# A change to a kernel

A Trainium2 kernel in Tile. Each change is traced through the code before it is run; then its result is given, and at the end why.

## The inputs

From the reference program:

~~~python
kernel_name = 'mk_sandwich_d1_jaxref_r4_36db59'
~~~

The reference program's inputs, by name, type and shape:

~~~text
L0_attn_x: float32 [8, 512, 512]
L0_attn_W_dkv: float32 [512, 128]
L0_attn_b_dkv: float32 [128]
L0_attn_W_dq: float32 [512, 128]
L0_attn_b_dq: float32 [128]
L0_attn_W_uk: float32 [128, 0]
L0_attn_b_uk: float32 [0]
L0_attn_W_uv: float32 [128, 512]
L0_attn_b_uv: float32 [512]
L0_attn_W_uq: float32 [128, 0]
L0_attn_b_uq: float32 [0]
L0_attn_W_qr: float32 [128, 512]
L0_attn_b_qr: float32 [512]
L0_attn_W_kr: float32 [512, 512]
L0_attn_b_kr: float32 [512]
L0_attn_W_o: float32 [512, 512]
L0_attn_b_o: float32 [512]
L0_ffn_SU_ug: float32 [512]
L0_ffn_SU_dp: float32 [2048]
L0_ffn_Wscale_ug: float32 [4096]
L0_ffn_Wscale_dp: float32 [512]
L0_ffn_W_up: float32 [2048, 512]
L0_ffn_W_gate: float32 [2048, 512]
L0_ffn_W_down: float32 [512, 2048]
~~~

## The kernel

This version passes the check below. Parts that the changes do not touch are left out, as marked.

~~~python
import math
from contextlib import ExitStack
import concourse.bass as bass
import concourse.tile as tile
from concourse import mybir
from concourse.bass import ds, ts
from concourse.masks import make_identity
from concourse._compat import with_exitstack
F32 = mybir.dt.float32
BF16 = mybir.dt.bfloat16
I32 = mybir.dt.int32
AF = mybir.ActivationFunctionType
ALU = mybir.AluOpType
AX = mybir.AxisListType
P = 128
NB, S, D = 8, 512, 512
DH, GH = 32, 4
NK = D // P
NT = S // P
INTER = 2048
NI = INTER // P
EPS = 1e-5
QSCALE = 1.0 / math.sqrt(DH)
C_BDKV, C_BDQ, C_BKR, C_BQR = 0, 1, 2, 6
# ... lines 25 to 45 left out
):
    nc = tc.nc
    PSUM = bass.MemoryType.PSUM
    const = ctx.enter_context(tc.tile_pool(name="const", bufs=1))
    stat = ctx.enter_context(tc.tile_pool(name="stat", bufs=12))
    dram = ctx.enter_context(tc.tile_pool(name="x1", bufs=1, space=bass.MemoryType.DRAM))
    x1d = [dram.tile([S, D], F32, name=f"x1d{b}", tag=f"x1d{b}") for b in range(NB)]
# ... lines 53 to 59 left out
    wsdp_bc = const.tile([P, D], F32, name="wsdp_bc")
    su = const.tile([P, NK, 1], F32, name="su")
    wsu = const.tile([P, NI], F32, name="wsu")
    bqs = const.tile([P, NK], F32, name="bqs")
    def scales():
        nc.vector.tensor_scalar_mul(bqs, pv[:, C_BQR : C_BQR + NK], QSCALE)
        nc.vector.tensor_scalar_mul(su[:, :, 0], pv[:, C_SU : C_SU + NK], 1.0 / math.sqrt(D))
# ... lines 67 to 70 left out
    qkv = ctx.enter_context(tc.tile_pool(name="a_qkv", bufs=2))
    xpool = ctx.enter_context(tc.tile_pool(name="a_x", bufs=1))
    xt_p = ctx.enter_context(tc.tile_pool(name="a_xt", bufs=2))
    def bn(dst, src, name):
        st = stat.tile([P, 6], F32, tag="st", name=f"st_{name}")
        nc.vector.bn_stats(out=st, in_=src)
        nc.vector.bn_aggr(out=dst, in_=st)
# ... lines 78 to 91 left out
    NP = NB // 2
# ... lines 93 to 97 left out
    wdd = dram.tile([P, NI * D], F32, name="wdd", tag="wdd")
    def room_of(u, name):
        pool, tag = (xpool, "x") if u % 3 == 0 else (xt_p, "xT")
        return pool.tile([P, NT, D], F32, tag=tag, name=name).rearrange("p t d -> p (t d)")
    def load_unit(p, i, what):
        t = room_of(units.index((p, i, what)), f"w_{p}_{i}_{what}")
        w = t.rearrange("p (s k m) -> p s k m", k=2, m=P)
        wt[p, i, what] = w
        for h in range(2):
            nc.sync.dma_start(
                out=w[:, 2 * h : 2 * h + 2].rearrange("p s k m -> p (s k) m"),
                in_=wsrc[what][:, ts(i + h * NH, P)].rearrange("(k p) m -> p k m", p=P),
# ... lines 110 to 116 left out
    rows = [(b, t) for b in range(NB) for t in range(NT)]
    room = {}
    xrow, xflat, xb = {}, {}, {}
    def in_load(j):
        b, t = rows[j]
        xrow[j] = room["xin"](f"xin_{b}_{t}")
        nc.sync.dma_start(out=xrow[j], in_=x1d[b][ts(t, P), :])
# ... lines 124 to 127 left out
    def in_shift(j):
        xr_, mv, rs = xrow[j]
        xrow[j] = xr_, rs, shift_of(mv, rs, 1, f"f{j}")
    def in_norm(j):
        xr_, rs, sh = xrow[j]
        nc.scalar.activation(xr_, xr_, AF.Identity, bias=sh[:, 0:1], scale=rs[:, 0:1])
        xrow[j] = xr_
    def in_step(j, had, n):
        if had:
            in_had(j)
            if j + 2 < n:
                in_shift(j + 2)
            return
        in_flip(j)
        if j + 3 < n:
            in_load(j + 3)
        if j + 1 < n:
            in_norm(j + 1)
        if j + 2 < n:
            in_stats(j + 2)
    def in_flip(j):
        ps = room["bank"](f"fxt_{j}").rearrange("p (k q) -> p k q", k=NK)
        for k in range(NK):
            nc.tensor.transpose(ps[:, k, :], xrow[j][:, ts(k, P)], ident)
        xflat[j] = room["flat"](f"xflat_{j}")
        nc.vector.tensor_mul(xflat[j], ps, su.to_broadcast([P, NK, P]))
    def in_had(j):
        b, t = rows[j]
        if t == 0:
            if b < 4:
                xb[b] = qkv.tile([P, NK, S], F32, tag=("kT", "qT")[b % 2], name=f"xb_{b}")
            else:
                xb[b] = home[b - 4] if b < 6 else xb[b - 6]
        ps = room["bank"](f"fxh_{j}").rearrange("p (k q) -> p k q", k=NK)
        nc.tensor.matmul(ps, lhsT=h128, rhs=xflat[j], start=True, stop=True)
# ... lines 163 to 169 left out
        d = xb[b][:, :, ts(t, P)]
# ... lines 171 to 173 left out
    def operand(p, k):
# ... lines 175 to 179 left out
        if p == 0 and k < 2:
            home.append(qkv.tile([P, NT, D], F32, tag="v", name=f"T{k + 1}"))
        if p == 0:
            o[f"T{k + 1}"] = home[k % 2][:, 2 * (k // 2) : 2 * (k // 2) + 2]
        else:
            b, half = [(0, 0), (0, 1), (1, 1), (1, 0)][k]
            o[f"T{k + 1}"] = xb[2 * p - 2 + b][:, 2 * half : 2 * half + 2]
        a, b = [(b12, b11), (b22, o.get("T1")), (b22, b12), (b21, o.get("T2"))][k]
        nc.vector.tensor_sub(o[f"T{k + 1}"], a, b)
    with ExitStack() as actx:
        wa = actx.enter_context(tc.tile_pool(name="wa", bufs=1))
        row = actx.enter_context(tc.tile_pool(name="a_row", bufs=4))
        cproj = actx.enter_context(tc.tile_pool(name="a_c", bufs=1))
        rp = actx.enter_context(tc.tile_pool(name="a_rope", bufs=3))
        pp = actx.enter_context(tc.tile_pool(name="a_p", bufs=1))
        fo = actx.enter_context(tc.tile_pool(name="a_fold", bufs=1))
        op = actx.enter_context(tc.tile_pool(name="a_o", bufs=2))
        sm = actx.enter_context(tc.tile_pool(name="a_sm", bufs=2))
        ps_s = actx.enter_context(tc.tile_pool(name="ps_s", bufs=3, space=PSUM))
        ps_o = actx.enter_context(tc.tile_pool(name="ps_o", bufs=1, space=PSUM))
        ps_f = actx.enter_context(tc.tile_pool(name="ps_f", bufs=1, space=PSUM))
        rdram = actx.enter_context(
            tc.tile_pool(name="rd", bufs=2, space=bass.MemoryType.DRAM)
        )
        actx.enter_context(tc.manual_schedule())
        xs, xr = {}, {}
        def load_x(b, by=1):
            xs[b] = xpool.tile([P, NT, D], F32, tag="x", name=f"x{b}")
            xv = x[b].rearrange("(c p) d -> p c d", p=P)
            for c in range(0, NT, by):
                nc.sync.dma_start(out=xs[b][:, c : c + by, :], in_=xv[:, c : c + by, :])
        def load_row(b, t):
            if b < NB - 1:
                xr[b, t] = row.tile([P, D], F32, tag="xr", name=f"xr_{b}_{t}", bufs=2)
            else:
                xr[b, t] = fo.tile(
                    [P, D], F32, tag="wwza"[t], name=f"xr_{b}_{t}", bufs=2 - t // 2
                )
            nc.sync.dma_start(out=xr[b, t], in_=x[b, ts(t, P), :])
        nc.vector.memset(wsdp_bc, 1.0)
        busy = ps_f.tile([P, S], F32, tag="f", name="busy")
        def keep_busy(n):
            for _ in range(n):
                nc.tensor.matmul(
                    busy[:, 0:P], lhsT=wsdp_bc[:, 0:P], rhs=wsdp_bc[:, P : 2 * P], start=True, stop=True
                )
        load_x(0)
        keep_busy(11)
        wdkv_sb = wa.tile([P, NK, P], F32, name="wdkv_sb")
        wdq_sb = wa.tile([P, NK, P], F32, name="wdq_sb")
        wkr_sb = wa.tile([P, NK, D], F32, name="wkr_sb")
        wuv_sb = wa.tile([P, D], F32, name="wuv_sb")
        wqr_sb = wa.tile([P, D], F32, name="wqr_sb")
        wo_sb = wa.tile([P, NK, D], F32, name="wo_sb")
        cs = wa.tile([P, 2, S], F32, name="cs")
        nc.sync.dma_start(out=wkr_sb, in_=wkr.rearrange("(k p) m -> p k m", p=P))
        nc.sync.dma_start(out=wdq_sb, in_=wdq.rearrange("(k p) m -> p k m", p=P))
        nc.sync.dma_start(out=wqr_sb, in_=wqr)
        nc.sync.dma_start(out=cs, in_=rope)
        ident_b = wa.tile([P, P], BF16, name="ident_b")
        ones_b = wa.tile([P, P], BF16, name="ones_b")
        ones_f = wa.tile([P, DH], F32, name="ones_f")
        bo3 = wa.tile([P, D], BF16, name="bo3")
        parts = []
        for i in range(2):
            parts.append(wa.tile([P, NT, GH, DH], BF16, name=f"parts{i}"))
        swap = [(i + DH // 2) % DH for i in range(DH)]
        xn, xT, cT, qT, kT, vv = {}, {}, {}, {}, {}, {}
        end = []
        def bank(wide, name):
            if wide or end:
                return ps_s.tile([P, 2, S], F32, tag="s", name=name)[:, 0, :]
            return ps_f.tile([P, S], F32, tag="f", name=name)
        made, small = [], []
        def out_bias_in():
            lin = row.tile([P, S], F32, tag="y", name="bo_in")
            nc.sync.dma_start(out=lin, in_=b_o.partition_broadcast(P))
# ... lines 257 to 262 left out
            made.append((lin, rep, repv))
        def out_bias():
            lin, rep, repv = made.pop()
            ps = bank(False, "ps_bo")
            for k in range(NK):
                nc.tensor.matmul(
                    ps, lhsT=repv[:, k, :], rhs=wo_sb[:, k, :], start=(k == 0), stop=(k == NK - 1)
                )
            nc.scalar.copy(rep, ps)
            small.append(lambda: nc.vector.tensor_add(lin, rep, lin))
            hi = row.tile([P, S], F32, tag="y", name="bo_hi")
            def upper_row():
                nc.vector.tensor_single_scalar(
                    hi.bitcast(I32), lin.bitcast(I32), -65536, op=ALU.bitwise_and
                )
            def keep(src, r):
                if r == 0:
                    nc.vector.tensor_scalar_mul(bo3, src, ident[:, 0:1])
                else:
                    nc.vector.scalar_tensor_tensor(
                        bo3, src, ident[:, r : r + 1], bo3, ALU.mult, ALU.add
                    )
            for r in range(2):
                small.append(upper_row)
                small.append(lambda r=r: keep(hi, r))
                small.append(lambda: nc.vector.tensor_sub(lin, lin, hi))
            small.append(lambda: keep(lin, 2))
        stats = {}
        def x_stats(b, t):
            if t == 0:
                stats[b] = stat.tile([P, NT, 2], F32, tag="mvx", name=f"mvx_{b}")
            bn(stats[b][:, t, :], xs[b][:, t, :], f"x{b}_{t}")
            if t == NT - 1:
                stats[b] = stats[b], inverse_std(stats[b], NT, f"x{b}")
# ... lines 297 to 299 left out
        def x_norm(b, t):
            rs, sh = stats[b]
            xn[b, t] = row.tile([P, D], F32, tag="xn", name=f"xn_{b}_{t}", bufs=3)
            nc.scalar.activation(
                xn[b, t], xs[b][:, t, :], AF.Identity, bias=sh[:, t : t + 1], scale=rs[:, t : t + 1]
            )
        def x_flip(b, t, wide=False):
            if t == 0:
                xT[b] = xt_p.tile([P, NK, S], F32, tag="xT", name=f"xT_{b}")
            ps = bank(wide, f"xt_{b}_{t}").rearrange("p (k q) -> p k q", k=NK)
            for k in range(NK):
                nc.tensor.transpose(ps[:, k, :], xn[b, t][:, ts(k, P)], ident)
            def leave():
                nc.scalar.copy(xT[b][:, :, ts(t, P)], ps)
            if wide:
                return leave
            leave()
        def compress(b, what, wide=False):
            w, col = {"ckv": (wdkv_sb, C_BDKV), "cq": (wdq_sb, C_BDQ)}[what]
            ps = bank(wide, f"ps_{what}_{b}")
            for k in range(NK):
                nc.tensor.matmul(
                    ps, lhsT=w[:, k, :], rhs=xT[b][:, k, :], start=(k == 0), stop=(k == NK - 1)
                )
            c = cproj.tile([P, S], F32, tag=what, name=f"{what}_{b}")
            nc.scalar.activation(c, ps, AF.Identity, bias=pv[:, col : col + 1])
            cT[b, what] = c
        def rotate(dst, ps, bias, scale, name, first=None, second=None):
            lin = rp.tile([P, S], F32, tag="lin", name=f"lin_{name}")
            nc.scalar.activation(lin, ps, AF.Identity, bias=bias, scale=scale)
            rotation(dst, lin, name, first, second)
        def rotation(dst, lin, name, first=None, second=None):
            def rest():
                rot = rp.tile([P, S], F32, tag="rot", name=f"rot_{name}", bufs=2)
                nc.vector.stream_shuffle(rot, lin, swap)
                (first or nc.gpsimd).tensor_mul(lin, lin, cs[:, 0, :])
                (second or nc.gpsimd).tensor_mul(rot, rot, cs[:, 1, :])
# ... lines 337 to 345 stand in the diff
            ps = bank(wide, f"ps_k_{b}_{g}")
            for k in range(NK):
                nc.tensor.matmul(
                    ps,
                    lhsT=wkr_sb[:, k, ts(g, P)],
                    rhs=xT[b][:, k, :],
                    start=(k == 0),
                    stop=(k == NK - 1),
                )
            rotate(
                kT[b][:, g, :], ps, pv[:, C_BKR + g : C_BKR + g + 1], 1.0, f"k{b}_{g}",
            )
        def query(b, g, wide=False):
            if g == 0:
                qT[b] = qkv.tile([P, NK, S], F32, tag="qT", name=f"qT_{b}")
            ps = bank(wide, f"ps_q_{b}_{g}")
            nc.tensor.matmul(
                ps, lhsT=wqr_sb[:, ts(g, P)], rhs=cT[b, "cq"], start=True, stop=True
            )
            rotate(
                qT[b][:, g, :], ps, bqs[:, g : g + 1], QSCALE, f"q{b}_{g}",
                *([nc.vector] * 2 if wide and b == g == 0 else []),
            )
        def value(b, t, wide=False):
            if t == 0:
                vv[b] = qkv.tile([P, NT, D], F32, tag="v", name=f"v_{b}")
            ps = bank(wide, f"ps_v_{b}_{t}")
            nc.tensor.matmul(
                ps, lhsT=cT[b, "ckv"][:, ts(t, P)], rhs=wuv_sb, start=True, stop=True
            )
            nc.scalar.copy(vv[b][:, t, :], ps)
        NF = D // 16
        folds = []
        def fold_load(n):
            w = fo.tile([P, NI, NF], F32, tag="w", name=f"fw_{n}", bufs=2)
            nc.sync.dma_start(
                out=w, in_=w_downT[:, ts(n, NF)].rearrange("(c p) m -> p c m", p=P)
            )
            folds.append((n, w))
        def fold(wide=False):
            n, w = folds.pop(0)
            ps = bank(wide, f"fd_{n}").rearrange("p (c m) -> p c m", c=NI)
            nc.tensor.matmul(ps, lhsT=h128, rhs=w, start=True, stop=True)
            z = fo.tile([P, NI, NF], F32, tag="z", name=f"fz_{n}")
            nc.scalar.copy(z, ps)
            fold_levels(n, w, z)
        def fold_levels(n, w, z):
            a = fo.tile([P, NI, NF], F32, tag="a", name=f"fa_{n}")
            def level(src, dst, h):
                sv = src.rearrange("p (a t b) n -> p a t (b n)", t=2, b=h)
                dv = dst.rearrange("p (a t b) n -> p a t (b n)", t=2, b=h)
                nc.vector.tensor_add(dv[:, :, 0, :], sv[:, :, 0, :], sv[:, :, 1, :])
                nc.vector.tensor_sub(dv[:, :, 1, :], sv[:, :, 0, :], sv[:, :, 1, :])
            def keep():
                nc.sync.dma_start(
                    out=wdd.rearrange("p (c m) -> p c m", c=NI)[:, :, ts(n, NF)], in_=w
                )
            levels.extend(
                [
                    lambda: level(z, a, 1),
                    lambda: level(a, z, 2),
                    lambda: level(z, a, 4),
                    lambda: level(a, w, 8),
                    keep,
                ]
            )
        levels = []
        HC = S // 2
        split_in_two = {}
        def half(h, ps, fn, b, what):
            cols = ts(h, HC)
            if fn is fold:
                n, w = folds[0]
                if h == 0:
                    split_in_two["z"] = fo.tile([P, NI, NF], F32, tag="z", name=f"fz_{n}")
                z = split_in_two["z"]
                blocks = ts(h, NI // 2)
                pv_ = ps.rearrange("p (c m) -> p c m", m=NF)
                nc.tensor.matmul(pv_, lhsT=h128, rhs=w[:, blocks, :], start=True, stop=True)
                def leave():
                    nc.scalar.copy(z[:, blocks, :], pv_)
                    if h == 1:
                        folds.pop(0)
                        fold_levels(n, w, z)
                return leave
            if fn is value:
                if what == h == 0:
                    vv[b] = qkv.tile([P, NT, D], F32, tag="v", name=f"v_{b}")
                nc.tensor.matmul(
# ... lines 435 to 440 stand in the diff
                w, bias = wkr_sb[:, :, ts(what, P)], pv[:, C_BKR + what : C_BKR + what + 1]
                if h == 0:
                    split_in_two["k"] = rp.tile([P, S], F32, tag="lin", name=f"lin_k{b}_{what}")
                dst = split_in_two["k"]
            else:
                w, col = {"ckv": (wdkv_sb, C_BDKV), "cq": (wdq_sb, C_BDQ)}[what]
                bias = pv[:, col : col + 1]
                if h == 0:
                    cT[b, what] = cproj.tile([P, S], F32, tag=what, name=f"{what}_{b}")
                dst = cT[b, what]
            for k in range(NK):
                nc.tensor.matmul(
                    ps, lhsT=w[:, k, :], rhs=xT[b][:, k, cols], start=k == 0, stop=k == NK - 1
                )
            def leave():
                nc.scalar.activation(dst[:, cols], ps, AF.Identity, bias=bias)
                if fn is key and h == 1:
                    rotation(kT[b][:, what, :], dst, f"k{b}_{what}")
            return leave
        brow, nms, pt, o_ps, o_sb, rec = {}, {}, {}, {}, {}, {}
        NG = NB * NK
        def row_max(n, qc):
            b, g = divmod(n, NK)
            if qc == 0:
                nms[n] = sm.tile([P, NT, GH], F32, tag="nm", name=f"nm_{n}")
            sp = [
                ps_s.tile([P, 2, S], F32, tag="s", name=f"s_{n}_{qc}_{h}") for h in range(2)
            ]
            for j in range(GH):
                rows = slice(j * DH, (j + 1) * DH)
                nc.tensor.matmul(
                    sp[j // 2][:, j % 2, :],
                    lhsT=qT[b][rows, g, ts(qc, P)],
# ... lines 474 to 495 left out
        def scores_t(n, c):
# ... lines 497 to 509 left out
            for j in range(GH):
                rows = slice(j * DH, (j + 1) * DH)
                nc.tensor.matmul(
                    sp[j // 2][:, j % 2, :],
                    lhsT=kT[b][rows, g, ts(c, P)],
                    rhs=qT[b][rows, g, :],
# ... lines 516 to 518 left out
            def weight(h):
                pt[n, c, h] = pp.tile(
                    [P, 2, S], F32, tag=f"p{c % 2}{h}", name=f"p_{n}_{c}_{h}", bufs=3 - c % 2
# ... lines 522 to 577 left out
        def divide(n):
            b, g = divmod(n, NK)
            if g == 0:
                oT[b] = op.tile([P, NK, S], F32, tag="oT", name=f"oT_{b}", bufs=1)
            nc.vector.tensor_mul(oT[b][:, g, :], o_sb[n], rec[n])
        def out_part(ps, b, qc, k):
            if k == 0:
                nc.tensor.matmul(ps, lhsT=ones_b, rhs=bo3, start=True, stop=False)
            nc.tensor.matmul(
                ps,
                lhsT=oT[b][:, k, ts(qc, P)],
# ... lines 589 to 592 left out
        def out_copy(ps, b, qc):
            ys[b, qc] = row.tile([P, D], F32, tag="y", name=f"y_{b}_{qc}")
            nc.scalar.copy(ys[b, qc], ps)
        def out_proj(b, qc):
            ps = bank(False, f"ps_y_{b}_{qc}")
# ... lines 598 to 600 left out
        def out_stats(b, qc):
# ... lines 602 to 604 left out
            if b < NB - 1:
# ... lines 606 to 609 left out
        def residual(b, qc):
            y, rs, sh = ys.pop((b, qc))
            nc.scalar.activation(y, y, AF.Identity, bias=sh[:, 0:1], scale=rs[:, 0:1])
            nc.gpsimd.tensor_add(y, xr[b, qc], y)
            ys[b, qc] = y
        def store(b, qc):
            nc.sync.dma_start(out=x1d[b][ts(qc, P), :], in_=ys.pop((b, qc)))
# ... lines 617 to 622 left out
        for t in range(NT):
            mv0.append(stat.tile([P, NT, 2], F32, tag="mvx", name=f"mvx_0_{t}"))
            bn(mv0[t][:, 0, :], xs[0][:, t, :], f"x0_{t}")
            norm0.append(inverse_std(mv0[t], 1, f"x0_{t}"))
# ... lines 627 to 630 left out
        for t in range(NT):
            xn[0, t] = row.tile([P, D], F32, tag="xn", name=f"xn_0_{t}", bufs=3)
            rs, sh = norm0[t]
            nc.scalar.activation(
                xn[0, t], xs[0][:, t, :], AF.Identity, bias=sh[:, 0:1], scale=rs[:, 0:1]
# ... lines 636 to 638 left out
            leaves.append(x_flip(0, t, True))
# ... lines 640 to 642 left out
        load_x(1, NT)
# ... lines 644 to 651 left out
        nc.vector.tensor_copy(ident_b, ident)
        for m in parts:
            nc.vector.memset(m, 0.0)
        key(0, 0, True)
        turn()
        compress(0, "cq", True)
        for t in range(NT - 1):
            x_stats(1, t)
        query(0, 0, True)
        turn()
        x_stats(1, NT - 1)
        key(0, 1, True)
        query(0, 1, True)
        turn()
        row_max(0, 0)
        row_max(0, 1)
        compress(0, "ckv", True)
        x_shift(1)
        row_max(0, 2)
        value(0, 0)
        value(0, 1, True)
        row_max(0, 3)
        for t in range(3):
            x_norm(1, t)
        key(0, 2)
        split(0)
        turn()
        row_max(1, 0)
        bias_rows(0)
        query(0, 2)
# ... lines 682 to 753 stand in the diff
        room["flat"] = lambda name: rp.tile([P, S], F32, tag="lin", name=name).rearrange(
            "p (k q) -> p k q", k=NK
        )
        room["a"] = room["flat"]
        room["z"] = lambda name: rp.tile([P, S], F32, tag="rot", name=name, bufs=2).rearrange(
            "p (k q) -> p k q", k=NK
        )
        room["bank"] = lambda name: bank(False, name)
# ... lines 762 to 771 stand in the diff
            if b > 0 and i - 2 in OUT:
                out_shift(b - 1, OUT[i - 2])
# ... lines 774 to 785 stand in the diff
            if b == NB - 1 and i == NK * NT - AHEAD + 1:
                end.append(True)
            second = scores_t(n, c)
# ... lines 789 to 802 stand in the diff
                bias_rows(n + 1)
                second()
            if c == 1 and n < NG - 1 or c == 3 and n < NG - 2:
                add_up(n, c)
            if n > NG - NK:
                if c == 1:
# ... lines 809 to 816 stand in the diff
            if u < NG * NT:
                row_max(*divmod(u, NT))
# ... lines 819 to 833 stand in the diff
            if b == NB - 2 and i == 8:
                for j in range(3):
                    in_load(j)
            elif b == NB - 2 and i == 11:
                in_stats(0)
                in_stats(1)
            elif b == NB - 2 and i == 13:
                in_shift(0)
                in_shift(1)
            elif b == NB - 2 and i == 14:
                in_norm(0)
            elif b == NB - 1 and 2 <= i < 5:
                load_unit(*units[i - 2])
            elif b == NB - 1 and 12 <= i:
# ... lines 848 to 856 stand in the diff
        weighed(NG - 1)
        b = NB - 1
        last = [
            ps_s.tile([P, 2, S], F32, tag="s", name=f"ps_y_{b}_{h}") for h in range(2)
        ]
        last = [last[qc // 2][:, qc % 2, :] for qc in range(NT)]
        while levels:
            levels.pop(0)()
        in_had(6)
        for k in range(NK):
            if k == 1:
                in_flip(7)
            elif k == 2:
                in_had(7)
                divide(NG - 2)
                sums(NG - 1, APART[NG - 1])
                divide(NG - 1)
            for qc in range(NT):
                out_part(last[qc], b, qc, k)
        for k in range(4):
            operand(0, k)
        for qc in range(NT):
            out_copy(last[qc], b, qc)
            out_stats(b, qc)
        for qc in range(NT):
            out_shift(b, qc)
        for qc in range(NT):
            y, rs, sh = ys.pop((b, qc))
            nc.vector.tensor_scalar(y, y, rs[:, 0:1], sh[:, 0:1], ALU.mult, ALU.add)
            nc.gpsimd.tensor_add(y, xr[b, qc], y)
            nc.gpsimd.dma_start(out=x1d[b][ts(qc, P), :], in_=y)
    fctx = ctx.enter_context(ExitStack())
    fctx.enter_context(tc.manual_schedule())
    fw = fctx.enter_context(tc.tile_pool(name="fw", bufs=1, reuse_waits="tile"))
    fs = fctx.enter_context(tc.tile_pool(name="fs", bufs=1, reuse_waits="tile"))
    ps_y = fctx.enter_context(tc.tile_pool(name="ps_y", bufs=1, space=PSUM, reuse_waits="tile"))
    ps_u = fctx.enter_context(tc.tile_pool(name="ps_u", bufs=4, space=PSUM, reuse_waits="tile"))
    def ubank(name):
        return ps_u.tile([P, S], F32, tag="u", name=name)
    room["xin"] = lambda name: fw.tile([P, D], F32, tag="xin", name=name, bufs=3)
# ... lines 897 to 903 left out
    def tt_tile(name):
        return fs.tile([P, 7 * P], F32, tag="tt", name=name, bufs=8)
    def pr_tile(name):
        return fs.tile([P, 2, S], F32, tag="pr", name=name, bufs=6)
# ... lines 908 to 959 left out
    psy0 = [ps_y.tile([P, D], F32, tag=f"y{t}", name=f"psy_0_{t}") for t in range(NT)]
# ... lines 961 to 963 left out
    wd_order = [f for b in range(NB - 1) for f in order_of(b)]
    wds = []
    def wd_load():
        if len(wds) < len(wd_order):
            t = fw.tile([P, D], F32, tag="wd", name=f"wd_{len(wds)}", bufs=3)
            nc.sync.dma_start(out=t, in_=wdd[:, ts(wd_order[len(wds)], D)])
            wds.append(t)
    wd_last = []
    def wd_load_last():
        n = len(wd_last)
        if n % 4 == 0:
            pool, tag = [(qkv, "kT"), (qkv, "qT"), (xt_p, "xT"), (xt_p, "xT")][n // 4]
            wd_home.append(
                xb[2 + n // 4] if n < 8 else pool.tile([P, NT, D], F32, tag=tag, name=f"wdl_{n // 4}")
            )
        wd_last.append(wd_home[-1][:, n % 4])
        nc.sync.dma_start(out=wd_last[n], in_=wdd[:, ts(order_of(NB - 1)[n], D)])
# ... lines 981 to 984 left out
    room["bank"] = ubank
    def product(p, i, what, n):
        w, rhs = wt[p, i, what], ops[p][OPERAND[n]]
        ps = ubank(f"{what}{n}_{p}_{i}")
# ... lines 989 to 994 left out
    def deep(p, i, n, gate, up, copied, place):
# ... lines 996 to 1000 left out
        def small(m):
# ... lines 1002 to 1004 left out
        if not inner:
            inner.extend(
                fs.tile([P, 2, HS], F32, tag="sig", name=f"inner{k}", bufs=4) for k in range(4)
            )
        turn = stream.index((p, i, n)) % 3
        m1, u2, m5, u3 = inner[0][:, 0], inner[0][:, 1], inner[1 + turn][:, 0], inner[1 + turn][:, 1]
        nc.scalar.copy(m1, small(1))
        nc.vector.tensor_add(gate[:, :HS], small(2), m1)
        place(1)
        nc.vector.tensor_add(u2, small(6), m1)
        nc.scalar.copy(m5, small(5))
        copied()
        place(2)
        nc.vector.tensor_add(u3, small(7), u2)
        nc.gpsimd.tensor_add(up[:, HS:], u3, m5)
        nc.vector.tensor_add(gate[:, HS:], small(3), u2)
        nc.gpsimd.tensor_add(gate[:, HS:], gate[:, HS:], m5)
        place(3)
        nc.vector.tensor_add(up[:, :HS], small(4), u3)
    gs = {}
    waiting = {b: [] for b in range(NB)}
# ... lines 1026 to 1029 left out
    def scale(b, f, c, s):
# ... lines 1031 to 1033 left out
        waiting[b].append((f, g, home, now[0]))
    def activate(s, c, f):
        nc.scalar.activation(s, c, AF.Silu, scale=pv[:, C_WSG + f : C_WSG + f + 1])
    def seven(p, i, what, filler, middle, hook):
        def use(c, b, half):
            f = i + half * NH
            if what == "g":
                gs[b, f] = fs.tile([P, S], F32, tag="sig", name=f"s_{b}_{f}", bufs=4)
                activate(gs[b, f], c, f)
            else:
                scale(b, f, c, gs.pop((b, f)))
# ... lines 1045 to 1073 left out
    def down_parts():
        b = turn_of[0]
        if b == NB - 1 or not waiting[b] or waiting[b][0][3] >= now[0]:
            return []
        f, g, home, _ = waiting[b].pop(0)
# ... lines 1079 to 1083 left out
        def part(t):
            if len(ys_) == t:
                ys_.append(ps_y.tile([P, D], F32, tag=f"y{t}", name=f"psy_{b}_{t}"))
            nc.tensor.matmul(
                ys_[t], lhsT=g[:, ts(t, P)], rhs=w, start=n == 0, stop=n == NI - 1
# ... lines 1089 to 1091 left out
            if t == NT - 1:
                free.append(home)
# ... lines 1094 to 1102 left out
    def finish(b, t, ps):
        if t == 0:
            fy[b] = fs.tile([P, NT, D], F32, tag="fy", name=f"fy_{b}")
# ... lines 1106 to 1109 left out
        mv = stat.tile([P, NT, 2], F32, tag="mvo", name=f"mvo_{b}", bufs=2)
        r, sr = [], []
        def residuals(t):
            for t in (t, t + 1):
                r.append(fs.tile([P, D], F32, tag=f"xres{t % 2}", name=f"xres_{b}_{t}"))
                nc.sync.dma_start(out=r[t], in_=x1d[b][ts(t, P), :])
        def norms(t):
            bn(mv[:, t, :], y[:, t], f"o{b}_{t}")
            if t == NT - 1:
                sr.append(inverse_std(mv, NT, f"o{b}"))
                residuals(0)
        def shift():
            sr.append(shift_of(mv, sr[0], NT, f"o{b}"))
        def close(t):
            rs, sh = sr
            nc.scalar.activation(
                y[:, t], y[:, t], AF.Identity, bias=sh[:, t : t + 1], scale=rs[:, t : t + 1]
            )
            nc.gpsimd.tensor_add(y[:, t], r[t], y[:, t])
            nc.sync.dma_start(out=out[b, ts(t, P), :], in_=y[:, t])
            if t == 1:
                residuals(2)
        for t in range(NT):
            ends.append(("vector", lambda t=t: norms(t)))
        ends.append(("vector", shift))
        for t in range(NT):
            ends.append(("scalar", lambda t=t: close(t)))
    def proceed(by=None):
        if ends and by in (None, ends[0][0]):
# ... lines 1139 to 1145 left out
    def prepare(p, i, n, at):
# ... lines 1147 to 1164 left out
        for kind in todo.get((i, n, at), ()):
            make(q, *kind)
    def make(q, kind, *which):
        if kind == "ops":
            ops[q] = {"B11": xb[2 * q][:, 0:2], "B21": xb[2 * q][:, 2:4], "B22": xb[2 * q + 1][:, 2:4]}
        elif kind == "tt":
            n, *k = which
            for k in k or range(3):
                deep_operand(q, n, k)
        elif kind == "T":
            operand(q, *which)
        else:
            deep_last(q, *which)
# ... lines 1178 to 1180 left out
    def pair(p, i, inputs):
        bA, bB = 2 * p, 2 * p + 1
        before = dict(rest_of)
# ... lines 1184 to 1189 left out
        def end(c, b, f):
            scale(b, f, c[:, 1], c[:, 0])
        def copied(n):
            if n in (1, 2, 6) and before:
                silu(*before[{1: "c22", 2: "c12", 6: "c21"}[n]])
            elif n == 5:
                silu(pr[2], bA, i)
            elif n in (7, 4):
                proceed("scalar")
            for fn in after.pop((n, 0), ()):
                fn()
        def place(n, at):
            if at in PARTS[n]:
                part()
            key = n, at
            if late and key in ((1, 2), (2, 2), (2, 3)):
                late.pop(0)()
            elif before and key in ((2, 2), (6, 3), (5, 1)):
                end(*before[{2: "c22", 6: "c12", 5: "c21"}[n]])
            elif key in ((6, 1), (6, 2)) and i > 0:
                nc.vector.tensor_add(pr[2][:, at - 1], pr[2][:, at - 1], pr[1][:, at - 1])
            elif key == (7, 1):
                end(pr[2], bA, i)
            elif key in ((1, 2), (7, 2), (4, 2)):
                proceed("vector")
            for fn in after.pop(key, ()):
                fn()
            prepare(p, i, n, at)
        after = {}
# ... lines 1219 to 1231 left out
        for n in ORDER:
            now[0] += 1
            q = stream.index((p, i, n))
# ... lines 1235 to 1245 left out
            pr[n] = new.get(n, new[1])
            deep(
                p, i, n, pr[n][:, 0], pr[n][:, 1], lambda n=n: copied(n), lambda at, n=n: place(n, at)
# ... lines 1249 to 1251 left out
            elif n == 6:
                add(6, 6, 1)
            elif n == 5:
                add(5, 5, 6)
            elif n == 7:
                add(6, 6, 7)
                add(7, 7, 5)
            elif n == 3:
                add(3, 3, 5)
            elif n == 4:
# ... lines 1262 to 1265 left out
    first = 2 * NT
    for _ in range(3):
        wd_load()
    for u, (p, i, what) in enumerate(units):
# ... lines 1270 to 1283 left out
        def middle():
            while steps:
                in_step(*steps.pop(0))
# ... lines 1287 to 1289 left out
        def hook(n):
            if sums and n != 1:
                sums.pop(0)()
            if u == 2 and n in (1, 2):
                in_stats(first + n - 1)
# ... lines 1295 to 1304 left out
            if n == 5 and len(steps) > 1:
                in_step(*steps.pop(0))
# ... lines 1307 to 1309 left out
        if u == 2:
            in_shift(first)
            in_shift(first + 1)
            in_norm(first)
        down()
    for p in range(1, NP):
        for i in range(NH):
            inputs = []
            if p + 1 < NP:
                for s in range(CUTS[i], CUTS[i + 1]):
                    inputs.append((2 * NT * (p + 1) + s // 2, s % 2, len(rows)))
# ... lines 1321 to 1324 left out
    for _ in range(8):
# ... lines 1326 to 1328 left out
    for k, (c, b, f) in rest_of.items():
        scale(b, f, c[:, 1], c[:, 0])
    b = NB - 1
    blocks = [g for _, g, _, _ in waiting[b]]
    assert order_of(b) == [f for f, _, _, _ in waiting[b]]
    def down_rows(ps, t, lo, hi):
        for n in range(lo, hi):
            nc.tensor.matmul(
                ps, lhsT=blocks[n][:, ts(t, P)], rhs=wd_last[n], start=n == 0, stop=n == NI - 1
            )
    def end_rows(ps, t, eng):
# ... lines 1340 to 1345 left out
        nc.scalar.activation(y, y, AF.Identity, bias=sh[:, 0:1], scale=rs[:, 0:1])
        eng.tensor_add(y, rest[t], y)
        nc.sync.dma_start(out=out[b, ts(t, P), :], in_=y)
# ... lines 1349 to 1351 left out
    ps = ubank("psz_0")
# ... lines 1353 to 1359 left out
    for t in range(NT):
        rest.append(fs.tile([P, D], F32, tag="sig", name=f"xres_{b}_{t}", bufs=4))
        nc.sync.dma_start(out=rest[t], in_=x1d[b][ts(t, P), :])
# ... lines 1363 to 1367 left out
        ps = following
# ... lines 1369 to 1384 left out
def kernel(**inputs):
# ... lines 1386 to 1389 left out
    at = lambda n: a["L0_attn_" + n]
    ff = lambda n: a["L0_ffn_" + n]
    packed = [at("b_dkv"), at("b_dq"), at("b_kr"), at("b_qr"), ff("SU_ug"), ff("SU_dp"), ff("Wscale_ug"), at("b_uv")]
    given = {
        "x": at("x"),
        "wdkv": at("W_dkv"),
        "wdq": at("W_dq"),
        "wkr": at("W_kr"),
        "wuv": at("W_uv"),
        "wqr": at("W_qr"),
        "wo": at("W_o"),
        "b_o": at("b_o"),
# ... lines 1402 to 1411 left out
    for name, v in given.items():
        v = np.ascontiguousarray(v)
        arrays[f"in_{name}"] = v
        args.append(
            nc.dram_tensor(f"in_{name}", v.shape, mybir.dt.from_np(v.dtype), kind="ExternalInput").ap()
        )
    args.append(nc.dram_tensor("out_0", (NB, S, D), F32, kind="ExternalOutput").ap())
# ... lines 1419 to 1422 left out
~~~

## The check

Each version is built for the chip and then run in the instruction-level simulator with its race detector on. The run must end, and the outputs must be finite and agree with the reference within bounds. A version can fail by a data race, a semaphore race, a deadlock, NaN or inf, wrong values, a read of memory that it has not written, or a refusal by the build. The simulator fills memory that was never written with NaN and refuses most reads of bytes that still belong to an earlier tile. Tile gives a tile its slot at its first write; tiles of one tag take their slots in the order in which the code first writes them, while other ready work may be reordered; a deadlock over slots is found when the kernel is built. The race detector takes semaphore waits and drains, with what follows from them, as order. Queue order serves between TensorE's matmuls and transposes, except in the row-tile case below; on another engine it does not order a compute instruction's write after an earlier compute instruction's read, whatever the distance. It also counts as data races, when nothing orders them, two engines on one PSUM bank and 32-partition quadrant, reads included; two matmuls from different row tiles of one tiling mode into one bank and quadrant; and two Pool instructions in which different Q7 cores both read or both write the same 16 partitions, the cores being counted from each operand's start partition. A wait on an engine's compute instruction covers its earlier compute instructions. Most reads of SBUF or PSUM bytes last written under another tensor's name are refused, padding included.

## Change 1, to the kernel above

~~~diff
--- before.py
+++ after.py
@@ -337,9 +337,11 @@
                 (first or nc.gpsimd).tensor_add(dst, lin, rot)
             turns.append(rest)
         turns = []
-        def turn():
+        def turn(one=False):
             while turns:
                 turns.pop(0)()
+                if one:
+                    return
         def key(b, g, wide=False):
             if g == 0:
                 kT[b] = qkv.tile([P, NK, S], F32, tag="kT", name=f"kT_{b}")
@@ -435,6 +437,22 @@
                     ps, lhsT=cT[b, "ckv"][:, ts(what, P)], rhs=wuv_sb[:, cols], start=True, stop=True
                 )
                 return lambda: nc.scalar.copy(vv[b][:, what, cols], ps)
+            if fn is query:
+                if what == h == 0:
+                    qT[b] = qkv.tile([P, NK, S], F32, tag="qT", name=f"qT_{b}")
+                if h == 0:
+                    split_in_two["q"] = rp.tile([P, S], F32, tag="lin", name=f"lin_q{b}_{what}")
+                dst = split_in_two["q"]
+                nc.tensor.matmul(
+                    ps, lhsT=wqr_sb[:, ts(what, P)], rhs=cT[b, "cq"][:, cols], start=True, stop=True
+                )
+                def leave():
+                    nc.scalar.activation(
+                        dst[:, cols], ps, AF.Identity, bias=bqs[:, what : what + 1], scale=QSCALE
+                    )
+                    if h == 1:
+                        rotation(qT[b][:, what, :], dst, f"q{b}_{what}")
+                return leave
             if fn is key:
                 if what == h == 0:
                     kT[b] = qkv.tile([P, NK, S], F32, tag="kT", name=f"kT_{b}")
@@ -682,72 +700,75 @@
         turn()
         row_max(1, 1)
         x_flip(1, 0)
-        BETWEEN = {
-            0: (x_flip, 1, 2), 1: (x_flip, 1, 3), 7: (query, 1, 0), 8: (query, 1, 1),
-            9: (query, 1, 2), 10: (query, 1, 3), 12: (x_flip, 2, 0), 13: (x_flip, 2, 1),
-        }
-        BEHIND = {7: (out_proj, -1, 0), 8: (out_proj, -1, 1), 9: (out_proj, -1, 2), 10: (out_proj, -1, 3)}
-        HALVES = {
-            15: ((value, 1, 1), (key, 1, 3)), 1: ((value, 0, 2), (compress, 1, "cq")),
-            3: ((value, 0, 3), (key, 1, 0)), 5: ((fold, 0, None), (key, 1, 1)),
-            11: ((fold, 0, None), (compress, 1, "ckv")), 13: ((value, 1, 0), (key, 1, 2)),
-        }
-        FIRST_BETWEEN = {
-            0: (x_flip, 1, 1), 1: (x_flip, 1, 2), 4: (x_flip, 1, 3), 9: (query, 1, 1),
-            10: (query, 1, 3), 12: (x_flip, 2, 0), 13: (x_flip, 2, 1),
-        }
-        FIRST_BEHIND = {
-            0: (value, 0, 2), 1: (key, 0, 3), 2: (query, 0, 3), 3: (value, 0, 3),
-            5: (compress, 1, "cq"), 6: (key, 1, 0), 7: (query, 1, 0), 9: (key, 1, 1),
-            11: (query, 1, 2), 12: (compress, 1, "ckv"),
-        }
+        plan = {}
+        def put(b, i, place, *work):
+            if len(work) == 1 or work[1] < NB:
+                plan.setdefault((NK * NT * b + i, place), []).append(work)
+        def both(b, i, small_, large):
+            large = large if large[1] < NB else None
+            small_ = small_ if len(small_) == 1 or small_[1] < NB else None
+            if large and small_:
+                for h in range(2):
+                    put(b, i + h, "behind", halves, 0, h, small_, large)
+            elif small_:
+                put(b, i, "behind", *small_)
+        def halves(_, h, small_, large):
+            ps = bank(False, f"ps_{large[0].__name__}_{large[1]}_{large[2]}_{h}")
+            both_ = [(*small_, None, None)[:3], large]
+            for leave in [half(h, ps[:, ts(n, HC)], *which) for n, which in enumerate(both_)]:
+                leave()
+        both(0, 0, (value, 0, 2), (key, 0, 3))
+        put(0, 2, "behind", query, 0, 3)
+        put(0, 3, "behind", value, 0, 3)
+        both(0, 4, (fold,), (compress, 1, "cq"))
+        both(0, 6, (query, 1, 0), (key, 1, 0))
+        put(0, 8, "behind", out_bias)
+        both(0, 9, (query, 1, 1), (key, 1, 1))
+        put(0, 11, "beside", query, 1, 2)
+        put(0, 11, "behind", compress, 1, "ckv")
+        both(0, 12, (value, 1, 0), (key, 1, 2))
+        put(0, 14, "beside", query, 1, 3)
+        put(0, 14, "behind", key, 1, 3)
+        for t in range(3):
+            put(0, 15 + t, "beside", value, 1, t + 1)
+        both(0, 15, (fold,), (compress, 2, "cq"))
+        for t, i in enumerate((0, 1, 4)):
+            put(0, i, "between", x_flip, 1, t + 1)
+        for t, i in enumerate((9, 12, 13, 16)):
+            put(0, i, "between", x_flip, 2, t)
+        for b in range(1, NB):
+            both(b, 1, (query, b + 1, 0), (key, b + 1, 0))
+            both(b, 3, (query, b + 1, 1), (compress, b + 1, "ckv"))
+            if b < NB - 1:
+                both(b, 5, (fold,), (key, b + 1, 1))
+            for t in range(NT):
+                put(b, 7 + t, "beside", value, b + 1, t)
+                put(b, 7 + t, "behind", out_proj, b - 1, t)
+            both(b, 11, (query, b + 1, 2), (key, b + 1, 2))
+            both(b, 13, (query, b + 1, 3), (key, b + 1, 3))
+            if b < NB - 1:
+                both(b, 15, (fold,), (compress, b + 2, "cq"))
+            for t, i in enumerate((8, 9, 12, 13)):
+                put(b, i, "between", x_flip, b + 2, t)
+        put(NB - 1, 3, "behind", fold)
+        put(NB - 1, 7, "beside", fold)
         OUT = {7: 0, 8: 1, 9: 2, 10: 3}
         APART = {n: (0, 2) for n in range(NG - NK, NG - 2)}
         APART[NG - 2], APART[NG - 1] = (0, 2, 3), (0, 1, 2, 3)
-        FOLDS = [4, 10, 15, NK * NT * (NB - 1) + 2]
-        READ = [0, 7, 12]
-        READ += [NK * NT * b + i for b in range(1, NB - 1) for i in (2, 8)]
-        READ.append(NK * NT * (NB - 1) - 1)
-        TWO = (7, 8, 9, 10, 15)
-        def halves(b, i):
-            for first, h in ((i, 0), ((i - 1) % (NK * NT), 1)):
-                if first not in HALVES or b == 0 and i < 13:
-                    continue
-                small_, large = HALVES[first]
-                d = -1 if first > i else 0
-                live = [
-                    (fn, b + n + d, what)
-                    for fn, n, what in (small_, large)
-                    if (b < NB - 1 if fn is fold else b + n + d < NB)
-                ]
-                if not live:
-                    return
-                if len(live) == 1:
-                    fn, *which = live[0]
-                    if h == 0:
-                        fn(*which)
-                    return
-                ps = bank(False, f"ps_{live[1][0].__name__}_{live[1][1]}_{live[1][2]}_{h}")
-                for leave in [half(h, ps[:, ts(n, HC)], *which) for n, which in enumerate(live)]:
-                    leave()
-        def piece(table, b, i, wide=False):
-            if b == 0 and table is BEHIND and i == 8:
-                out_bias()
-            pieces = table if b else FIRST_BETWEEN if table is BETWEEN else FIRST_BEHIND
-            if i in pieces:
-                fn, d, what = pieces[i]
-                if 0 <= b + d < NB:
-                    fn(b + d, what, *([True] if wide else []))
-            if table is BEHIND:
-                halves(b, i)
-            at = NK * NT * b + i
-            if at in FOLDS and (table is BETWEEN) == (i == 15 or b == NB - 1):
-                fold(wide)
-            if b == NB - 1 and (i, table is BEHIND) in ENTRY:
-                in_step(*ENTRY[i, table is BEHIND], 2 * NT)
+        READ = [1]
+        for b in range(NB - 1):
+            READ += [NK * NT * b + 12, NK * NT * (b + 1) + 2]
+        READ[-1] = NK * NT * (NB - 1)
+        READ.append(NK * NT * (NB - 1) + 4)
+        def piece(place, b, i):
+            for fn, *which in plan.get((NK * NT * b + i, place), ()):
+                fn(*which, *([True] if place == "beside" else []))
+            entry = i, {"between": False, "behind": True}.get(place)
+            if b == NB - 1 and entry in ENTRY:
+                in_step(*ENTRY[entry], 2 * NT)
         places = [
-            (0, False), (4, False), (4, True), (5, True), (6, True), (8, False), (10, False),
-            (11, True), (12, False), (12, True), (13, True), (14, True), (15, True),
+            (0, False), (1, True), (2, True), (4, False), (4, True), (5, True), (6, True),
+            (8, False), (11, True), (12, True), (13, True), (14, True), (15, True),
         ]
         ENTRY = {place: divmod(s, 2) for s, place in enumerate(places)}
         room["xin"] = lambda name: row.tile([P, D], F32, tag="xn", name=name, bufs=3)
@@ -762,10 +783,12 @@
         def early(b, i):
             if b > 0 and i - 3 in OUT:
                 residual(b - 1, OUT[i - 3])
-            if b + 2 < NB and i in (11, 12, 14):
-                x_norm(b + 2, (11, 12, 14).index(i))
-            if i == 0 and 0 < b + 1 < NB:
-                x_norm(b + 1, 3)
+            if b + 2 < NB and i in NORMS[b > 0]:
+                x_norm(b + 2, NORMS[b > 0].index(i))
+            if b == i == 0:
+                x_norm(1, 3)
+        NORMS = [(8, 11, 12, 14), (7, 8, 9, 11)]
+        STATS = [(3, 4, 5, 6), (1, 2, 3, 5)]
         def later(b, i):
             if b > 0 and i - 1 in OUT:
                 out_stats(b - 1, OUT[i - 1])
@@ -774,12 +797,14 @@
             if b > 0 and i - 5 in OUT:
                 store(b - 1, OUT[i - 5])
             if b + 2 < NB:
-                if i == 4:
-                    load_x(b + 2, NT)
-                elif 6 <= i < 10:
-                    x_stats(b + 2, i - 6)
-                elif i == 10:
+                if b == 0 and i == 1:
+                    load_x(2, NT)
+                elif i in STATS[b > 0]:
+                    x_stats(b + 2, STATS[b > 0].index(i))
+                elif i == STATS[b > 0][-1] + 1:
                     x_shift(b + 2)
+                elif i == 14 and b + 3 < NB:
+                    load_x(b + 3, NT)
         for t in range(NG * NT):
             n, c = divmod(t, NT)
             b, i = divmod(t, NK * NT)
@@ -789,14 +814,14 @@
             ends_group = c == NT - 1 and n + 1 < NG
             if not ends_group:
                 second()
-            turn()
+            turn(True)
             if c == 0 and n > 1:
                 invert(n - 2)
             if c == 3 and n > 1:
                 divide(n - 2)
             last_steps = t + AHEAD >= NG * NT
             if last_steps:
-                piece(BETWEEN, b, i)
+                piece("between", b, i)
             if t > 0:
                 weigh(*divmod(t - 1, NT))
             if ends_group:
@@ -809,8 +834,8 @@
                     sums(n - 1, APART[n - 1])
             elif c == 2 and n > 0:
                 sums(n - 1)
-            if not last_steps and (i not in TWO or b == NB - 1):
-                piece(BETWEEN, b, i)
+            if not last_steps:
+                piece("between", b, i)
             if c == 0 and n > 0:
                 weighed(n - 1)
             u = t + AHEAD
@@ -819,15 +844,15 @@
                 if u % NT == NT - 1:
                     split(u // NT)
             early(b, i)
-            turn()
+            turn(True)
             if c == 0 and 0 < n <= NG - NK:
                 add_pairs(n - 1)
             later(b, i)
             if b == 0 and i == 6:
                 out_bias_in()
-            if levels and (c > 0 or 0 < i and b < 1):
+            if levels and (c > 0 or b == NB - 1):
                 levels.pop(0)()
-            if small:
+            elif small:
                 small.pop(0)()
             if t in READ:
                 fold_load(READ.index(t))
@@ -848,9 +873,8 @@
                 load_row(b, i - 12)
             elif b == NB - 1 and i in (8, 10):
                 combine(*units[i // 2 - 4][1:])
-            if i in TWO and b < NB - 1:
-                piece(BETWEEN, b, i, True)
-            piece(BEHIND, b, i)
+            piece("beside", b, i)
+            piece("behind", b, i)
             if n == NG - 1 and c == 2:
                 invert(NG - 2)
         weigh(NG - 1, NT - 1)
~~~

### Trace

1. Hunks in order.
- `turn(one=False)`: pops one queued rotation when called as `turn(True)`.
- `half` gains a `query` branch: matmul into half a PSUM bank, ScalarE into an `rp` tile of tag "lin" (bufs 3), rotation into `qT` at h == 1.
- `plan`/`put`/`both`/`halves`/`piece` replace the tables. They move x_flip, key, query, value, compress, out_proj and fold, and touch, among others, tags "f", "s", "lin", "xT", "cq", "ckv", "qT", "kT", "v", "w", "z", "a".
- `READ` gets new steps; `places` moves three entry steps.
- `early`/`later`: new NORMS, STATS and load_x steps; tags "xn" and "x".
- Loop: `turn(True)` twice, the level pop gated by `c > 0 or b == NB - 1`, `elif small`, new piece calls.

2. Query half: are operands and bank legal? `ps[:, ts(n, HC)]` is 256 fp32 columns of one 2 KiB bank. `wqr_sb[:, ts(what, P)]` and `cT[b, "cq"][:, cols]` are SBUF operands, with output 128x256. The small group is start and stop in one matmul; then the key group's first matmul clears the written-bits of the whole bank. The Trainium skill's page on PSUM says that clears bits, not data, so the finished query half survives, and the key group fills only its own columns. Both leaves run on ScalarE after both groups. Sound.

3. Do rotations fall behind with `turn(True)`? For b=1: `both(b, 1, ...)` reaches h=1 at i=2 and queues two rests. Step i=3 calls `turn(True)` twice, and both pop before the behind piece of i=3 asks for another "lin". At b=0: i=7 queues two, popped at 8; i=10 two, popped at 11 before `query(1, 2, True)` beside; i=14 queues two, popped at 15. "lin" never needs more than its three slots. The prologue still has plain `turn()`. Closed by the two calls per step.

4. x pipeline. "x" has one slot. `load_x(2, NT)` at t=1 in `later` follows `x_norm(1, 3)` in `early` at t=0. Block 0: stats at 3-6, shift at 7, norms at 8, 11, 12, 14, flips between at 9, 12, 13, 16; each norm is issued in an earlier step than its flip. `load_x(3)` at 14 follows the norm of row 3 in that step's `early`. Middle block b=3: stats 1, 2, 3, 5, shift 6, norms 7, 8, 9, 11, flips 8, 9, 12, 13, next load 14. Block 4 loads x7; b=5 loads nothing. "xn" with 3 slots: xn(2,0) at t=8 takes the slot of xn(1,1), flipped at t=0. Order holds.

5. cq and ckv have one slot each. `compress(2, "cq")` halves are at t=15 and 16; `query(1, 3)` was beside at 14. Its h=0 columns need flips 9 and 12, its h=1 columns flips 13 and 16 (between, before behind). For b=1, query(2,0) at t=17 follows. ckv of b=2 is at t=19-20, after value(1,3) at t=17. Block 6 reads cq of 7 written at t=95-96. No stale read here.

6. kT/qT/v: the first rotation into qT[2] is at t=19 and takes qT[0]'s slot; the scores of block 0 are issued by t=15. vv[2] at t=23 takes vv[0], whose `weigh` calls end at t=16. Closed by those step numbers.

7. Fold counts. READ is 1, 12, 18, 28, 34, 44, 50, 60, 66, 76, 82, 92, 98, 108, 112, 116: sixteen loads. Consumption: t=4, 15, 21, 31, 37, 47, 53, 63, 69, 79, 85, 95, 101, then 111 (`compress` of 8 is dropped, so plain `fold` behind), 115 behind, 119 beside: sixteen. Each load precedes its fold.

8. "w" has two slots, each held until `keep`. Does a load meet an unreleased slot? First: n0's levels pop at 6, 7, 9, 10, 11, keep at 11; n2 loads at 18. Middle: n2's keep is at 29, n4 loads at 34. n11's keep is at 102, n13 loads at 108; n12's keep is at 109, n14 loads at 112.

9. Last block, where pops run every step. n13 (folded at 111): pops 112-116, keep at 116; n15 loads at 116 after that step's pop. n14 (folded at 115): 117-121, keep at 121. n15 (folded at 119 beside, after that step's pop): 122, 123, 124 for the first three levels, 125 for `level(a, w, 8)`, 126 for `keep`. "z": n15's write at 119 comes after n14's third level at 119. The last actions end inside the loop (t up to 127).

10. What else takes tag "w" near 126? `load_row` for the last block: `fo.tile([P, D], F32, tag="wwza"[t], ..., bufs=2 - t // 2)`, called as `load_row(b, i - 12)` under `12 <= i`. At t=124, xr_7_0 takes fw_14's slot, free since 121. At t=125, xr_7_1 is also tag "w". One slot holds xr_7_0, read only by the final `nc.gpsimd.tensor_add(y, xr[b, qc], y)`; the other holds fw_15, whose last reader is `keep` at t=126.

11. Can the load pass? It is `nc.sync.dma_start(out=xr[b, t], ...)`, needing fw_15 released by the DMA of `keep`, which is also `nc.sync.dma_start` and written one step later. The block is under `tc.manual_schedule()`, so the sync queue takes the row load first; it waits for an instruction behind it on its own queue. A cycle. Before the change, the last fold was at 114, so its five levels ended well before 125.

12. Could the count be off by one? Fifteen items (n13, n14, n15) pop one per step from 112, with the list never empty: n14 arrives at 115, n15 at 119. Item 15 is at 126. The pop precedes `load_row` within a step, but at 125 it is item 14. The `while levels` after the loop comes later still. Rows 2 and 3 ("z" at 126, "a" at 127) meet tiles last read at 124 and 125, so only row 1 is caught.

13. Remaining: `places` keeps 13 entries in increasing step order; `elif small` only delays the bias rows.

14. Weighing: the slot cycle on "w" at t=125 is fixed by the written order and would be met when slots are assigned. The only escape is a builder that moves `keep` ahead of the row load despite the manual schedule. No race or wrong value was found elsewhere. The forecast is a deadlock found at build.

Verdict before the run: it deadlocks (chance of passing: 10 in 100).

### Result

The version deadlocked.

~~~text
DeadlockException: Deadlock detected!
Tile xr_0_3_1990 (needed by I-1991, InstDMACopy from kernel.py::218) is waiting for a slot of tag 'xr' of pool 'a_row' (bufs=2); all of that tag's slots are held by xr_0_1_1858, xr_0_2_1923.
Tile y_0_3_1938 (needed by I-1939, InstTensorCopy from kernel.py::613) is waiting for a slot of tag 'y' of pool 'a_row' (bufs=4); all of that tag's slots are held by bo_in_761, y_0_0_1737, y_0_1_1805, y_0_2_1873.
Tile ps_b_7_1958 (needed by I-1959, InstMatmult from kernel.py::509) is waiting for a slot of tag 'f' of pool 'ps_f' (bufs=1); all of that tag's slots are held by ps_y_0_3_1932.
If the tiles on a line above must be live at the same time, raise bufs= for their tag or give some of them another tag.
  line 1443, in kernel: with tile.TileContext(nc) as tc:
~~~

## Trying a fix

`y_0_3`, written by `out_copy` at t=26, finds tag "y" full: `bo_in`, `y_0_0`, `y_0_1`, `y_0_2`. The waits of `xr_0_3` and `ps_b_7` follow from it. `out_bias` queues eight items at t=8. Under `elif small`, they run only where no level pops: t=12, 13, 14, 15, 16, 20, 24, 28. So `keep(lin, 2)`, the last reader of `bo_in`, comes at t=28, as does the store of `y_0_0`. `out_proj(0, 0)` at t=23 would also read `bo3` without its third row. Step 13 missed this. The bias must finish before t=23; restoring `if small` gives t=9 to 16, whereas putting small items first would delay the levels and their "w" slots. Step 10's "w" cycle at t=125 remains; reordering row tags puts the second "w" row after `keep` at t=126.

~~~diff
--- before.py
+++ after.py
@@ -214,5 +214,5 @@
             else:
                 xr[b, t] = fo.tile(
-                    [P, D], F32, tag="wwza"[t], name=f"xr_{b}_{t}", bufs=2 - t // 2
+                    [P, D], F32, tag="wzaw"[t], name=f"xr_{b}_{t}", bufs=2 if t % 3 == 0 else 1
                 )
             nc.sync.dma_start(out=xr[b, t], in_=x[b, ts(t, P), :])
@@ -853,5 +853,5 @@
             if levels and (c > 0 or b == NB - 1):
                 levels.pop(0)()
-            elif small:
+            if small:
                 small.pop(0)()
             if t in READ:
~~~

`bo_in` and `bo_hi` are free by t=16, before block 0's first output row at t=23, and `bo3` is complete. In the last block, row 1 takes "z" at t=125 after its last read at 124, row 2 takes "a" at 126 after 125, and row 3 takes "w" at 127 after `keep` at 126. Sizes and slot counts stay the same. The remaining risk is a fault after t=26 that the first deadlock hid, perhaps resting on left-out lines. Chance of passing: 77 in 100.

The patched version passed the check.

The run confirms that the two edits together build and pass; the patched version was not run on a chip. It cures the fault. It gives up the rule that a step pops either a level or a bias item: t=9, 10 and 11 now pop both. The reordered row tags were not tested alone, so the run does not prove that hunk necessary; the printed lines support it.

## Why change 1 failed

A tile's slot is freed only after its last use, and under `tc.manual_schedule()` each engine issues its work in written order. The wait closes on VectorE: the statistics of row 3, in `later` at t=27, need the copy and are written before `keep(lin, 2)`, which alone would free `bo_in`. The other three slots wait for the stores of `y_0_0` to `y_0_2`, at t=28 to 30. These stand on the sync queue behind the load of `xr_0_3`, which waits for `residual(0, 1)`, whose ScalarE activation comes after the copy. That `out_stats` reads the copy on VectorE and issues that load rests on lines left out; the full tags and their holders are in the message. Before the change, levels and bias items had separate `if`s, so the eight items ended at t=16 whatever the folds did.

On a chip. The build stops while the instructions are being ordered, so no program exists and nothing reaches a chip.

The trace in hindsight. The outcome was reached by another cause than the one reported: the trace decided on the "w" slots at t=125 (steps 10 to 12), while the build stopped over "y" at t=26. One clause of step 13 is false: "`elif small` only delays the bias rows". That delay holds a slot that the output rows need.

Step 1 is wrong in two details that do not matter here: `places` drops two entries and adds two, which shifts eight of the thirteen, and `out_proj` keeps its steps 7 to 10.

The counts of steps 7 to 12 hold on recount. Their cycle is not in the message and was not run by itself; the patched version does not have it, since row 1 no longer needs a "w" slot at t=125.

To carry over. When a change makes one deferred work list wait behind another, recount the step of each delayed item, and compare the last use of every tile it holds with the first write of the tile that will need that slot.
